# A change to a kernel

A Trainium2 kernel in raw Bass. Each change is traced through the code before it is run; then its result is given, and at the end why.

## The inputs

From the reference program:

~~~python
kernel_name = 'mk_decoder_postln_d1_seqx_r2_e2dfc6'
~~~

The reference program's inputs, by name, type and shape:

~~~text
x: float32 [2, 2048, 512]
ctx_1024: float32 [2, 77, 512]
mask_Bx1x1xS2_ff0: float32 [2, 1, 1, 77]
L0_attn_Wqkv: float32 [1536, 512]
L0_attn_Wout: float32 [512, 512]
L0_attn_bout: float32 [512]
L0_xattn_Wq: float32 [512, 512]
L0_xattn_bq: float32 [512]
L0_xattn_Wk: float32 [512, 512]
L0_xattn_bk: float32 [512]
L0_xattn_Wv: float32 [512, 512]
L0_xattn_bv: float32 [512]
L0_xattn_Wo: float32 [512, 512]
L0_xattn_bo: float32 [512]
L0_ffn_w1: float32 [8, 512, 256]
L0_ffn_b1: float32 [8, 256]
L0_ffn_w2: float32 [8, 256, 512]
L0_ffn_b2: float32 [8, 512]
L0_ffn_centroids: float32 [8, 512]
L0_ffn_w_route: float32 [8, 512]
~~~

## The kernel

This version passes the check below. Parts that the changes do not touch are left out, as marked.

~~~python
from contextlib import ExitStack
import concourse.bass as bass
from concourse import mybir
F32, F16, BF16 = mybir.dt.float32, mybir.dt.float16, mybir.dt.bfloat16
ALU, ACT, AX = mybir.AluOpType, mybir.ActivationFunctionType, mybir.AxisListType
B, T, D, H, DH = 2, 2048, 512, 16, 32
S2 = 77
E, DE = 8, 256
N = B * T
P = 128
KT = D // P
HG = P // DH
NG = H // HG
CH = 512
NC = N // CH
CPB = T // CH
TT = CH // P
# ... lines 18 to 20 left out
XS = 32.0
WS = 512.0
UN = 1.0 / (XS * WS)
QK = XS * XS
MASKED = -1e30
TERMS = ((0, 0), (1, 0), (0, 1))
class Count:
    def __init__(self, nc, stack, name, per):
        self.sem, self.per = stack.enter_context(nc.semaphore(name)), per
    def lead(self, engine, made=0):
        engine.sem_inc(self.sem, self.per - made)
    def at(self, lap, k):
        return (lap + 1) * self.per + k + 1
def sems(nc, stack, name, n):
    return [stack.enter_context(nc.semaphore(f"{name}{s}")) for s in range(n)]
# ... lines 36 to 39 left out
def stored_at(n):
    return 16 * n + 1
def project(nc, S, xT, wqkvT, ctxT, wk, wv, woutT, wq, wo, w1, w2, centroids, routeT, smalls, bk, bv,
            q_parts, k_parts, v_rows, w_parts, k_blocks, v_ctx):
    OT = 2 * KT
    PER = OT + TT
    NB, NQ, NV, NU = 8, 4, 2, 2
# ... lines 47 to 49 left out
    pieces = [(src.rearrange("(t p) n -> p t n", p=P), [half(part[:]) for part in S[name]], None)
# ... lines 51 to 71 left out
    with ExitStack() as stack:
        sb = lambda *a: stack.enter_context(nc.sbuf_tensor(*a))
        sem = lambda name: stack.enter_context(nc.semaphore(name))
        w_raw = sb("w_raw", [P, KT, 3 * D], F32)
        w_hi, w_lo = sb("w_hi", [P, KT, 3 * D], F16), sb("w_lo", [P, KT, 3 * D], F16)
        x_raw = sb("x_raw", [P, NU, KT, CH], F32)
        x_hi, x_lo = sb("x_hi", [P, NU, KT, CH], F16), sb("x_lo", [P, NU, KT, CH], F16)
        qk_out = sb("qk_out", [P, NQ, 2, CH], F16)
        v_out = sb("v_out", [P, NV, D], F32)
        raw = sb("piece_raw", [P, RAWS, KT * D], F32)
        cut = sb("piece_cut", [P, RAWS, 2, KT * D], F16)
        ctx = sb("ctx", [P, KT, KVC], F32)
        blocks = sb("blocks", [P, B, NG, HG * S2], F32)
# ... lines 85 to 111 left out
        def _(sp):
# ... lines 113 to 140 left out
            for u in range(NC):
                for o in range(OT):
                    k = u * OT + o
                    sp.wait_ge(dve_took, taken(NUMBER["qk", u, o])[1])
                    parts = q_parts if o < KT else k_parts
                    f = (o % KT) * P
                    sp.dma_start(parts[:, f:f + P, u * CH:(u + 1) * CH].rearrange("s p n -> p s n"),
# ... lines 148 to 192 left out
        def _(act):
            def weights(n):
                act.wait_ge(w_loaded[n], 16)
                cols = slice(n * D, (n + 1) * D)
                nc.scalar.activation(w_hi[:, :, cols], w_raw[:, :, cols], ACT.Copy, scale=WS).then_inc(w_hi_ready, 1)
            def split_x(u):
# ... lines 199 to 201 left out
                nc.scalar.activation(x_hi[:, u % NU], x_raw[:, u % NU], ACT.Copy, scale=XS).then_inc(x_hi_ready, 1)
            def split_piece(n):
# ... lines 204 to 207 left out
                nc.scalar.activation(piece_parts(n)[0], raw[:, n % RAWS], ACT.Copy, scale=WS).then_inc(piece_hi, 1)
# ... lines 209 to 212 left out
            for u in range(NC):
                for o in range(OT):
# ... lines 215 to 218 left out
                    nc.scalar.activation(qk_out[:, k % NQ, 0], prod[:, n % NB], ACT.Copy,
                                         scale=UN * XS).then_inc(hi_ready, 1)
# ... lines 221 to 227 left out
                if u == CTX:
                    act.wait_ge(cleared, 1)
                    act.wait_ge(ctx_loaded, 48)
                    for g in range(NG):
                        n = NUMBER["key", u, g]
                        act.wait_ge(prod_ready, n + 1)
                        for h in range(HG):
                            rows = slice(h * DH, (h + 1) * DH)
                            last = nc.scalar.activation(
                                blocks[rows, :, g, h * S2:(h + 1) * S2],
                                prod[rows, n % NB, 0:KVC].rearrange("p (b s) -> p b s", b=B), ACT.Identity,
                                bias=bk_sb[rows, g:g + 1])
                        last.then_inc(act_took, 1)
        @block.vector
        def _(dve):
            def weights(n):
                dve.wait_ge(w_hi_ready, n + 1)
                cols = slice(n * D, (n + 1) * D)
                nc.vector.scalar_tensor_tensor(w_lo[:, :, cols], w_raw[:, :, cols], WS, w_hi[:, :, cols],
                                               ALU.mult, ALU.subtract).then_inc(w_lo_ready, 1)
            def split_x(u):
                dve.wait_ge(x_hi_ready, u + 1)
                nc.vector.scalar_tensor_tensor(x_lo[:, u % NU], x_raw[:, u % NU], XS, x_hi[:, u % NU],
                                               ALU.mult, ALU.subtract).then_inc(x_lo_ready, 1)
            def split_piece(n):
                dve.wait_ge(piece_hi, n + 1)
                hi, lo = piece_parts(n)
                nc.vector.scalar_tensor_tensor(lo, raw[:, n % RAWS], WS, hi, ALU.mult,
                                               ALU.subtract).then_inc(piece_lo, 1)
# ... lines 257 to 260 left out
            for u in range(NC):
                for o in range(OT):
                    k, n = u * OT + o, NUMBER["qk", u, o]
                    dve.wait_ge(hi_ready, k + 1)
                    nc.vector.scalar_tensor_tensor(qk_out[:, k % NQ, 1], prod[:, n % NB], UN * XS, qk_out[:, k % NQ, 0],
                                                   ALU.mult, ALU.subtract).then_inc(dve_took, 1)
# ... lines 267 to 270 left out
                for j in range(TT):
# ... lines 272 to 275 left out
                    nc.vector.tensor_scalar(v_out[:, k % NV], prod[:, n % NB], UN, None, ALU.mult).then_inc(dve_took, 1)
# ... lines 277 to 279 left out
                if u == 2:
                    dve.wait_ge(norm_ready, 1)
                    nc.vector.tensor_scalar(cent[:], cent[:], cent_rn[:], None, ALU.mult).then_inc(cent_ready, 1)
# ... lines 283 to 289 left out
                if u == CENT:
# ... lines 291 to 296 left out
                    nc.vector.tensor_scalar(S["route_p"][0][:], route_raw[:], WS, None,
                                            ALU.mult).then_inc(route_ready, 1)
                    dve.wait_ge(route_ready, 1)
                    nc.vector.scalar_tensor_tensor(S["route_p"][1][:], route_raw[:], WS, S["route_p"][0][:], ALU.mult,
                                                   ALU.subtract).then_inc(route_ready, 1)
        @block.tensor
        def _(pe):
            def product(n):
                if n >= NB:
                    who, count = taken(n - NB)
                    pe.wait_ge(act_took if who == "act" else dve_took, count)
# ... lines 308 to 346 left out
def self_attention(nc, S, x_rows, q_parts, k_parts, v_rows, o_parts, inv_rows):
    NR = 3 * DH
    NM = NR + 2
    GROUPS = B * NG
    LAPS = GROUPS // 2
    KU = [(c, kt) for c in range(CPB) for kt in range((c + 1) * TT)]
    VU = [(c, kt, h) for c, kt in KU for h in range(HG)]
    AUX = []
    for c in range(CPB):
        AUX += [("max", c, (j, h, s)) for j in range(TT) for h in range(HG) for s in range(c + 1)] + [("rows", c, None)]
    NKU, NVU, NAUX = len(KU), len(VU), len(AUX)
# ... lines 358 to 361 left out
    RING = 3
# ... lines 363 to 376 left out
    SCALE = DH ** -0.5 / QK
    LAST_TILE = [max(n for n, k in enumerate(KU) if k[0] == c) for c in range(CPB)]
    CHUNK_OF = {t: c for c, t in enumerate(LAST_TILE)}
    def schedule():
        off = lambda c, kt: max(kt - c * TT, 0) * P
        steps = [0.06 + 0.6 * (CH - off(c, kt)) / CH for c, kt, _ in VU]
        busy = [0.0] * NVU
        for t in LAST_TILE:
            busy[(t * HG + HG - 1 + INVERTED) % NVU] += 0.2
        cost = []
        for what, c, unit in AUX:
            if what == "rows":
# ... lines 389 to 392 left out
        rate = (sum(cost) + sum(busy)) / sum(steps)
        ends = [sum(cost[:n + 1]) for n in range(NAUX)]
        spent = [sum(rate * a - b for a, b in zip(steps[:u], busy[:u])) for u in range(NVU + 1)]
        def done(u, lead):
            t = spent[u % NVU] + lead + (u // NVU) * ends[-1]
            laps, rest = divmod(t, ends[-1])
            return int(laps) * NAUX + sum(e <= rest + 1e-9 for e in ends)
        lead = 0.0
        starts = [min(n for n, v in enumerate(VU) if v[0] == c) for c in range(CPB)]
        turns = [n for n, x in enumerate(AUX) if x[0] == "rows"]
        while any(done(starts[c] - READY, lead) <= turns[c] for c in range(CPB)):
            lead += 0.2
        most = 0
        out = []
        for u in range(NVU + 1):
            most = max(most, done(u, lead))
            out.append(most)
        out[NVU] = out[0] + NAUX
        return out
    DONE = schedule()
    def done_by(p):
        return DONE[p % NVU] + p // NVU * NAUX
# ... lines 415 to 428 left out
    def unit_at(s, lag, first, end):
        p = s - lag
        return None if (first is not None and p < first) or (end is not None and p >= end) else p
    def tile_at(s, lag, first, end):
        p = unit_at(s, lag, first, end)
        return p // HG if p is not None and p % HG == HG - 1 else None
    def chunk_at(s, lag, first, end):
        k = tile_at(s, lag, first, end)
        return k // NKU * CPB + CHUNK_OF[k % NKU] if k is not None and k % NKU in CHUNK_OF else None
    AHEAD = AUX.index(("rows", 0, None)) + 10
    def aux_at(s, first, end):
        if first is not None:
            reached = [AHEAD + (done_by(TAIL) - AHEAD) * n // TAIL for n in (s, s + 1)]
        else:
            reached = done_by(s), done_by(s + 1)
        return [n for n in range(*reached) if end is None or n < 2 * NAUX]
    with ExitStack() as stack:
        sb = lambda *a: stack.enter_context(nc.sbuf_tensor(*a))
        ps = lambda *a: stack.enter_context(nc.psum_tensor(*a))
        q_pair = [sb(f"q_pair{a}", [NM, HG, T], F16) for a in range(2)]
        k_pair = [sb(f"k_pair{a}", [NM, HG, T], F16) for a in range(2)]
        v_sb = [sb(f"v_sb{a}", [P, T // P, P], F32) for a in range(2)]
        probs = sb("probs", [P, NP, HG, CH], F32)
        total = sb("total", [P, 2, HG, CH], F32)
# ... lines 453 to 465 stand in the diff
        inv = sb("inv", [P, 2, CH], F32)
        o_sb = sb("o_sb", [P, CH], F32)
        o_out = sb("o_out", [P, 2, 2, CH], F16)
        st_ps = ps("st_ps", [P, RING, CH], F32)
        s_ps = ps("s_ps", [P, RING, CH], F32)
        o_ps = ps("o_ps", [P, CH], F32)
        den_ps = ps("den_ps", [P, CH], F32)
        made, const_ready, factors_ready = (stack.enter_context(nc.semaphore(s)) for s in
                                            ("made", "const_ready", "factors_ready"))
        qk_loaded = [sems(nc, stack, f"qk_loaded{a}_", CPB) for a in range(2)]
        v_loaded = sems(nc, stack, "v_loaded", 2)
        o_stored = sems(nc, stack, "o_stored", 2)
        rows_moved = sems(nc, stack, "rows_moved", 2)
        den_moved, inv_stored, inv_loaded = (stack.enter_context(nc.semaphore(s)) for s in
                                             ("den_moved", "inv_stored", "inv_loaded"))
        st_ready = Count(nc, stack, "st_ready", 2 * NVU)
        exp_done = Count(nc, stack, "exp_done", 2 * NVU)
        pv_done = Count(nc, stack, "pv_done", 2 * NKU)
        den_ready = Count(nc, stack, "den_ready", 2 * CPB)
        o_taken = Count(nc, stack, "o_taken", 2 * CPB)
        den_taken = Count(nc, stack, "den_taken", 2 * CPB)
        added = Count(nc, stack, "added", 2 * len(ADDS))
# ... lines 488 to 494 stand in the diff
        split_done = Count(nc, stack, "split_done", 2 * CPB)
        block = stack.enter_context(nc.Block())
        @block.gpsimd
        def _(pool):
            nc.gpsimd.memset(ones[:], 1.0).then_inc(made, 1)
            nc.gpsimd.memset(ident_f[:], 0.0).then_inc(made, 1)
            nc.gpsimd.memset(future_f[:], 0.0).then_inc(made, 1)
            pool.wait_ge(made, 3)
            nc.gpsimd.affine_select(out=ident_f[:], in_=ident_f[:], compare_op=ALU.not_equal, fill=1.0, base=0,
                                    pattern=[[-1, P]], channel_multiplier=1).then_inc(made, 1)
            for n, sign in enumerate((1, -1)):
                nc.gpsimd.affine_select(out=future_f[:, n], in_=future_f[:, n], compare_op=ALU.is_ge, fill=MASKED,
# ... lines 507 to 515 stand in the diff
            pool.wait_ge(factors_ready, 2)
            added.lead(pool)
            scaled.lead(pool)
            split_done.lead(pool)
            def step(i, s, first, end):
                k = tile_at(s, 1, first, end)
                if k is not None and k % NKU in ADDS:
                    c, n = KU[k % NKU][0], adds_upto(k) - 1
                    starts = k % NKU == POOLED[c][1]
                    pool.wait_ge(exp_done.sem, exp_done.at(i, HG * k + HG - 1))
                    off = max(KU[k % NKU][1] - c * TT, 0) * P
                    summed = total[:, c % 2]
# ... lines 528 to 533 left out
                    last = nc.gpsimd.tensor_tensor(summed[:, :, off:], other[:, :, off:], probs[:, k % NP, :, off:],
                                                   ALU.add)
                    if starts and off:
                        last = nc.gpsimd.tensor_copy(summed[:, :, 0:off], other[:, :, 0:off])
                    last.then_inc(added.sem, 1)
                c = chunk_at(s, SCALED, first, end)
                if c is not None:
                    pool.wait_ge(inv_loaded, 16 * (2 * CPB * i + c + 1))
                    pool.wait_ge(split_done.sem, split_done.at(i, c - 1))
                    nc.gpsimd.tensor_tensor(o_sb[:], o_raw[:, c % 2], inv[:, c % 2],
                                            ALU.mult).then_inc(scaled.sem, 1)
                c = chunk_at(s, LOWER, first, end)
                if c is not None:
                    pool.wait_ge(o_hi_done.sem, o_hi_done.at(i, c))
                    nc.gpsimd.tensor_tensor(o_out[:, c % 2, 1], o_sb[:], o_out[:, c % 2, 0],
                                            ALU.subtract).then_inc(split_done.sem, 1)
            laps(pool, step)
        @block.sync
        def _(sp):
            def load(g, a, c):
                b, f = g // NG, (g % NG) * P
                cols = bass.ds(b * T + c * CH, CH)
                for pair, parts, order in ((k_pair[a], k_parts, (0, 0, 1)), (q_pair[a], q_parts, (0, 1, 0))):
                    for r, part in enumerate(order):
                        sp.dma_start(pair[r * DH:(r + 1) * DH, :, c * CH:(c + 1) * CH],
                                     parts[part, bass.ds(f, P), cols].rearrange("(h p) n -> p h n", p=DH)).then_inc(
                                         qk_loaded[a][c], 16)
                if c == 0:
                    sp.dma_start(v_sb[a][:], v_rows[bass.ds(b * T, T), bass.ds(f, P)].rearrange(
                        "(t p) f -> p t f", p=P)).then_inc(v_loaded[a], 16)
            def turn(i, n):
                c = n // NAUX * CPB + AUX[n % NAUX][1]
                sp.wait_ge(s_read.sem, s_read.at(i, n))
# ... lines 567 to 573 stand in the diff
                        turn(i, n)
                if end is not None and s == TAIL:
                    for a in range(2):
                        sp.wait_ge(o_stored[a], stored_at(CPB * (LAPS - 1)))
                    load_rows(sp, S, x_rows, o_parts, 0)
                for c in range(CPB):
                    k = tile_at(s, REFILLED[c], first, end)
                    if k is not None and k % NKU == NKU - 1 and (end is None or k < 0):
                        sp.wait_ge(pv_done.sem, pv_done.at(i, k))
                        load(2 * i + k // NKU + 2, k // NKU % 2, c)
                c = chunk_at(s, DEN_MOVED, first, end)
                if c is not None:
                    sp.wait_ge(den_taken.sem, den_taken.at(i, c))
                    sp.dma_start(inv_small[:, c % 2], den[0:P:DH, c % 2]).then_inc(den_moved, 16)
                c = chunk_at(s, INV_STORED, first, end)
                if c is not None:
                    sp.wait_ge(recips.sem, recips.at(i, c))
                    sp.dma_start(inv_rows[c % 2].rearrange("h (a b) -> (h a) b", b=CH // DH),
                                 inv_small[:, c % 2]).then_inc(inv_stored, 16)
                c = chunk_at(s, INV_LOADED, first, end)
                if c is not None:
                    sp.wait_ge(inv_stored, 16 * (2 * CPB * i + c + 1))
                    sp.dma_start(inv[:, c % 2], inv_rows[c % 2].rearrange("h (a n) -> h a n", a=1).broadcast_to(
                        [HG, DH, CH])).then_inc(inv_loaded, 16)
                c = chunk_at(s, STORED, first, end)
                if c is not None:
# ... lines 600 to 602 left out
                    sp.dma_start(o_parts[:, bass.ds(f, P), bass.ds(b * T + c % CPB * CH, CH)].rearrange(
                        "s p n -> p s n"), o_out[:, c % 2]).then_inc(o_stored[c % 2], 16)
            start_stored(sp, o_stored, rows_moved)
            for c in range(CPB):
                load(0, 0, c)
            for n in range(AHEAD):
                if AUX[n][0] == "rows":
                    turn(0, n)
            for c in range(CPB):
                if REFILLED[c] <= TAIL:
                    load(1, 1, c)
            laps(sp, step)
            for a in range(2):
                sp.wait_ge(o_stored[a], stored_at(CPB * LAPS))
                sp.wait_ge(rows_moved[a], stored_at(2 * CPB * LAPS))
        @block.scalar
        def _(act):
            exp_done.lead(act)
# ... lines 621 to 627 stand in the diff
                    off = max(kt - c * TT, 0) * P
                    k = p // HG
                    act.wait_ge(st_ready.sem, st_ready.at(i, p))
                    if h == 0:
                        act.wait_ge(pv_done.sem, pv_done.at(i, k - NP))
                        act.wait_ge(added.sem, added.at(i, adds_upto(k - NP) - 1))
                    nc.scalar.activation(probs[:, k % NP, h, off:], st_ps[:, p % (2 * NVU) % RING, off:], ACT.Exp,
                                         scale=SCALE).then_inc(exp_done.sem, 1)
                c = chunk_at(s, TAKEN[0], first, end)
                if c is not None:
                    act.wait_ge(pv_done.sem, pv_done.at(i, c // CPB * NKU + LAST_TILE[c % CPB]))
                    act.wait_ge(scaled.sem, scaled.at(i, c - 2))
                    nc.scalar.activation(o_raw[:, c % 2], o_ps[:], ACT.Copy).then_inc(o_taken.sem, 1)
                c = chunk_at(s, TAKEN[1], first, end)
                if c is not None:
                    act.wait_ge(den_ready.sem, den_ready.at(i, c))
                    nc.scalar.activation(den[:, c % 2], den_ps[:], ACT.Copy, scale=1.0 / XS).then_inc(den_taken.sem, 1)
                c = chunk_at(s, UPPER, first, end)
                if c is not None:
# ... lines 647 to 656 stand in the diff
                slot = n % (2 * NAUX) % RING
# ... lines 658 to 678 stand in the diff
                c = chunk_at(s, INVERTED, first, end)
                if c is not None:
                    dve.wait_ge(den_moved, 16 * (2 * CPB * i + c + 1))
                    nc.vector.reciprocal(inv_small[:, c % 2], inv_small[:, c % 2]).then_inc(recips.sem, 1)
            for n in range(AHEAD):
                aux(0, n)
            laps(dve, step)
        @block.tensor
        def _(pe):
            for count in (st_ready, pv_done, den_ready, s_ready):
                count.lead(pe)
            def aux(i, n):
                what, c, unit = AUX[n % NAUX]
                k = n // NAUX * CPB + c
                slot, a = n % (2 * NAUX) % RING, k // CPB % 2
# ... lines 694 to 703 stand in the diff
                    pe.wait_ge(qk_loaded[a][c], 6 * 16 * (i + k // (2 * CPB) + 1))
                width = CH if s < c else (j + 1) * P
                q0 = c * CH + j * P
                diagonal = s == c
                last = nc.tensor.matmul(s_ps[:, slot, 0:width], q_pair[a][0:NR, h, q0:q0 + P],
                                        k_pair[a][0:NR, h, s * CH:s * CH + width], start=True, stop=not diagonal)
                if diagonal:
                    last = nc.tensor.matmul(s_ps[:, slot, width - P:width], ident[:], future[:, 0],
                                            start=False, stop=True)
                last.then_inc(s_ready.sem, 1)
            def scores(i, p):
                c, kt, h = VU[p % NVU]
                a, slot = p // NVU % 2, p % (2 * NVU) % RING
                if kt == h == 0:
                    k = p // NVU * CPB + c
                    pe.wait_ge(rows_moved[k % 2], stored_at(2 * (CPB * i + k // 2 + 1)))
                off = max(kt - c * TT, 0) * P
                pe.wait_ge(exp_done.sem, exp_done.at(i, before(p, RING, 2 * NVU)))
                diagonal = kt >= c * TT
                last = nc.tensor.matmul(st_ps[:, slot, off:], k_pair[a][:, h, kt * P:(kt + 1) * P],
                                        q_pair[a][:, h, c * CH + off:(c + 1) * CH], start=True, stop=not diagonal)
                if diagonal:
                    last = nc.tensor.matmul(st_ps[:, slot, off:off + P], ident[:], future[:, 1], start=False, stop=True)
                last.then_inc(st_ready.sem, 1)
            heads = [slice(h * DH, (h + 1) * DH) for h in range(HG)]
            def values(i, k):
                c, kt = KU[k % NKU]
                a, off = k // NKU % 2, max(kt - c * TT, 0) * P
                final = k % NKU == LAST_TILE[c]
                if kt == 0:
                    if c == 0:
                        pe.wait_ge(v_loaded[a], 16 * (i + k // (2 * NKU) + 1))
                    pe.wait_ge(o_taken.sem, o_taken.at(i, k // NKU * CPB + c - 1))
                pe.wait_ge(exp_done.sem, exp_done.at(i, HG * k + HG - 1))
                for h, out in enumerate(heads):
                    last = nc.tensor.matmul(o_ps[out, off:], v_sb[a][:, kt, out], probs[:, k % NP, h, off:],
# ... lines 740 to 760 left out
            def step(i, s, first, end):
                p = unit_at(s, 0, first, end)
                if p is not None:
                    scores(i, p)
                todo = aux_at(s, first, end)
                for n in todo[:1]:
                    aux(i, n)
                k = tile_at(s, VALUES, first, end)
                if k is not None:
                    values(i, k)
                k = tile_at(s, SUMS, first, end)
                if k is not None:
                    sums(i, k)
                c = chunk_at(s, TOTALS, first, end)
                if c is not None:
# ... lines 776 to 782 stand in the diff
            laps(pe, step)
def load_rows(sp, S, x_rows, o_parts, n):
    rows = bass.ds(n * CH, CH)
    sp.dma_start(S["x1"][:], x_rows[rows, :].rearrange("(j p) d -> p j d", p=P)).then_inc(S["x_loaded"], 16)
    sp.dma_start(S["oT"][:], o_parts[:, :, rows].rearrange("s (t p) n -> p s t n", p=P)).then_inc(S["oT_loaded"], 16)
def chains(nc, W, S, weights, x_rows, o_parts, mask, k_blocks, v_ctx, out):
    KS = HG * S2
    SCALE = DH ** -0.5
    USES = (["dve"] * TT + ["dve"] * TT + ["act"] * KT + ["dve"] * (TT * NG)
            + ["act"] * HG + (["act"] * HG + ["dve"]) * (NG - 1) + ["dve"] + ["dve"] * TT + ["dve"] * TT
            + ["dve"] + ["act"])
    AT_OUT, AT_T1, AT_Q = 0, TT, 2 * TT
    AT_S = AT_Q + KT
    AT_PV = AT_S + TT * NG
    AT_O = AT_PV + (HG + 1) * NG
    AT_TURN = [AT_PV + max(g * (HG + 1) - 1, 0) for g in range(NG)]
    AT_VAL = [AT_TURN[g + 1] + HG for g in range(NG - 1)] + [AT_O - 1]
# ... lines 800 to 818 left out
    x1T = W["work"][:, 0].bitcast(F16).rearrange("p (s t n) -> p s t n", s=2, t=KT)
    xq = W["work"][:, 1].rearrange("p (t n) -> p t n", t=KT)
    ident, power = W["ident"], W["power"]
    def turned(g):
        return W["work"][0:S2, g % 2].rearrange("p (h n) -> p h n", h=HG)
    def nth(uses, k):
        return uses[:k].count(uses[k])
    with ExitStack() as stack:
        sb = lambda *a: stack.enter_context(nc.sbuf_tensor(*a))
# ... lines 828 to 840 left out
        def count(name, per):
            return Count(nc, stack, name, 2 * per)
        def sem(name):
            return stack.enter_context(nc.semaphore(name))
# ... lines 845 to 847 left out
        c_ready = count("c_ready", NUSE)
        act_read = count("act_read", USES.count("act"))
        dve_read = count("dve_read", USES.count("dve"))
        hi_ready = count("hi_ready", TT + NG + TT)
        biased = count("biased", 2)
        summed, spread, varied = count("summed", 2 * TT), count("spread", 2 * TT), count("varied", 2)
        rooted = count("rooted", 2)
        normed = count("normed", 2 * TT)
        masked = count("masked", 1)
        smaxed, shifted, exped = count("smaxed", TT), count("shifted", TT), count("exped", TT)
        ssummed, inverted, probs_ready = count("ssummed", TT), count("inverted", TT), count("probs_ready", TT)
        squared, square_held, norm_rooted = count("squared", TT), count("square_held", 1), count("norm_rooted", 1)
        routed = count("routed", 13)
        gate_exped, gated = count("gate_exped", 1), count("gated", 1)
        f_ready = count("f_ready", NUNIT)
        gelu_done = count("gelu_done", 2 * E)
        h_hi, h_lo = count("h_hi", 2 * E), count("h_lo", 2 * E)
        added = count("acc_added", TT * (E + 1))
        summed3, spread3, varied3 = count("summed3", TT), count("spread3", TT), count("varied3", 1)
        rooted3, normed3 = count("rooted3", 1), count("normed3", TT)
        block = stack.enter_context(nc.Block())
        def at(c, i, u, k):
            return c.at(i, u * (c.per // 2) + k)
# ... lines 871 to 874 left out
        def program(chain, experts=None, finish=None):
            def slot(i, u, with_chain=True, with_experts=True):
# ... lines 877 to 884 left out
            return slot
        def run(engine, slot, weights_used=False):
            slot(-1, 1, with_experts=False)
            if weights_used:
                engine.wait_ge(w_loaded, 16 * len(weights))
            with engine.Fori(0, LOOPED) as i:
                slot(i, 0)
                slot(i, 1)
            slot(LOOPED, 0)
            slot(LOOPED, 1, with_chain=False)
        def lead(engine, chain_counts, expert_counts):
            for c in chain_counts:
                c.lead(engine, made=c.per // 2)
            for c in expert_counts:
                c.lead(engine)
        @block.sync
        def _(sp):
# ... lines 902 to 927 left out
            for s in stored:
                sp.wait_ge(s, stored_at(NC // 2))
        @block.gpsimd
        def _(pool):
            lead(pool, (biased, rooted, probs_ready, norm_rooted), (rooted3,))
# ... lines 933 to 935 left out
            def root(var, c, width):
                nc.gpsimd.tensor_tensor(var, var, power[:, 0:width], ALU.pow).then_inc(c.sem, 1)
            def chain(i, u, stage):
# ... lines 939 to 946 left out
                elif stage.startswith("scores"):
                    at_end = int(stage[-1])
                    for j in ([at_end - 1] if at_end else []) + ([at_end] if at_end == TT - 1 else []):
                        pool.wait_ge(inverted.sem, at(inverted, i, u, j))
                        nc.gpsimd.tensor_tensor(soft[:, j], soft[:, j], ssum[:, j, :].rearrange(
                            "p (h a) -> p h a", a=1).broadcast_to([P, H, S2]), ALU.mult).then_inc(probs_ready.sem, 1)
# ... lines 953 to 963 left out
        def _(act):
            lead(act, (act_read, hi_ready, exped, squared, gate_exped), (gelu_done,))
# ... lines 966 to 968 left out
            def chain(i, u, stage):
                p = parity(u)
                if stage in ("turn1", "turn2"):
                    k0, dst = (AT_T1, x1T) if stage == "turn1" else (AT_T2, x2T[p])
                    for j in range(TT):
                        bank = wait_product(i, u, k0 + j)
                        nc.scalar.activation(dst[:, 0, :, j * P:(j + 1) * P], bank.rearrange("p (t n) -> p t n", t=KT),
                                             ACT.Copy, scale=XS).then_inc(hi_ready.sem, 1)
                elif stage == "query":
                    for o in range(KT):
                        bank = wait_product(i, u, AT_Q + o)
                        nc.scalar.activation(xq[:, o], bank, ACT.Identity, bias=W["bq_sb"][:, o:o + 1],
                                             scale=UN).then_inc(act_read.sem, 1)
# ... lines 982 to 985 left out
                elif stage.startswith("probs"):
                    g = int(stage[-1])
                    for h in range(HG):
                        bank = wait_product(i, u, AT_TURN[g] + h)
                        nc.scalar.activation(turned(g)[:, h], bank[0:S2], ACT.Copy).then_inc(act_read.sem, 1)
                elif stage.startswith("pv"):
                    g = int(stage[-1])
                    bank = wait_product(i, u, AT_VAL[g])
                    nc.scalar.activation(oT[:, 0, g], bank, ACT.Copy, scale=XS).then_inc(hi_ready.sem, 1)
# ... lines 995 to 1000 left out
                elif stage == "gate":
# ... lines 1002 to 1004 left out
                    nc.scalar.activation(gT[p][:], bank[0:E].rearrange("e (j n) -> e j n", j=TT),
                                         ACT.Copy).then_inc(act_read.sem, 1)
            def experts(i, u, f, kind, e, j):
                if kind == "hidden":
# ... lines 1009 to 1011 left out
                    nc.scalar.activation(hidden[:, n % 2], fps[:, (u * NUNIT + f) % FB], ACT.Gelu,
                                         bias=W["b1_sb"][:, n:n + 1], scale=UN).then_inc(gelu_done.sem, 1)
            run(act, program(chain, experts))
        @block.vector
        def _(dve):
            lead(dve, (dve_read, summed, spread, varied, normed, masked, smaxed, shifted, ssummed, inverted,
# ... lines 1018 to 1021 left out
            def lo_part(i, u, k, hi_index, dst, hi):
# ... lines 1023 to 1026 left out
                nc.vector.scalar_tensor_tensor(dst, bank, XS, hi, ALU.mult, ALU.subtract).then_inc(dve_read.sem, 1)
            def spreads(rows, st, ag, rs, c, i, u, which, source, k0):
                c_sum, c_spread, c_var, _, _ = c
                for j in range(TT):
# ... lines 1031 to 1033 left out
                    nc.vector.bn_stats(st[:, j], rows[:, j]).then_inc(c_sum.sem, 1)
# ... lines 1035 to 1043 left out
            def norm(rows, ag, rs, c, i, u, which):
                c_root, c_norm = c[3:]
                dve.wait_ge(c_root.sem, at(c_root, i, u, which))
                for j in range(TT):
                    nc.vector.tensor_scalar(rows[:, j], rows[:, j], ag[:, j, 0:1], rs[:, j:j + 1], ALU.subtract,
                                            ALU.mult).then_inc(c_norm.sem, 1)
            chain_norm = (summed, spread, varied, rooted, normed)
            def softmax_start(i, u, j):
                for g in range(NG):
                    bank = wait_product(i, u, AT_S + j * NG + g)
                    nc.vector.scalar_tensor_tensor(
                        soft[:, j, g * HG:(g + 1) * HG], bank[:, 0:KS].rearrange("p (h s) -> p h s", h=HG), SCALE,
                        mask_sb[:].rearrange("p (a s) -> p a s", a=1).broadcast_to([P, HG, S2]), ALU.mult,
                        ALU.add).then_inc(dve_read.sem, 1)
                dve.wait_ge(dve_read.sem, at(dve_read, i, u, nth(USES, AT_S + j * NG + NG - 1)))
                nc.vector.reduce_max(smax[:, j], soft[:, j], AX.X).then_inc(smaxed.sem, 1)
                dve.wait_ge(smaxed.sem, at(smaxed, i, u, j))
                nc.vector.tensor_tensor(soft[:, j], soft[:, j], smax[:, j].rearrange("p (h a) -> p h a", a=1)
                                        .broadcast_to([P, H, S2]), ALU.subtract).then_inc(shifted.sem, 1)
            def softmax_end(i, u, j):
                dve.wait_ge(exped.sem, at(exped, i, u, j))
                nc.vector.reduce_sum(ssum[:, j], soft[:, j], AX.X).then_inc(ssummed.sem, 1)
                dve.wait_ge(ssummed.sem, at(ssummed, i, u, j))
                nc.vector.reciprocal(ssum[:, j], ssum[:, j]).then_inc(inverted.sem, 1)
            def chain(i, u, stage):
                p = parity(u)
                if stage == "out":
                    dve.wait_ge(biased.sem, at(biased, i, u, 0))
                    for j in range(TT):
                        bank = wait_product(i, u, AT_OUT + j)
                        nc.vector.scalar_tensor_tensor(x1[:, j], bank, UN, x1[:, j], ALU.mult,
# ... lines 1075 to 1082 left out
                elif stage.startswith("scores"):
                    j = int(stage[-1])
                    if j == 0:
                        dve.wait_ge(kv_loaded, 48 * (chunk(i, u) + 1))
                        nc.vector.tensor_scalar(mask_sb[:], mask_sb[:], NEG, None, ALU.mult).then_inc(masked.sem, 1)
# ... lines 1088 to 1096 left out
                elif stage == "out2":
                    dve.wait_ge(biased.sem, at(biased, i, u, 1))
                    dve.wait_ge(stored[p], stored_at(i + u))
                    for j in range(TT):
                        bank = wait_product(i, u, AT_O + j)
                        nc.vector.scalar_tensor_tensor(x2[p][:, j], bank, UN, x1[:, j], ALU.mult,
# ... lines 1103 to 1110 left out
                elif stage == "route":
# ... lines 1112 to 1116 left out
                    nc.vector.scalar_tensor_tensor(weight[:], bank[:, :, 0:E], UN, wide(rnorm[:]), ALU.mult,
                                                   ALU.mult).then_inc(routed.sem, 1)
                    dve.wait_ge(routed.sem, at(routed, i, u, 0))
                    half = TT // 2
                    nc.vector.scalar_tensor_tensor(logit[:, 0:half], bank[:, 0:half, E:2 * E], UN, weight[:, 0:half],
                                                   ALU.mult, ALU.add).then_inc(routed.sem, 1)
                    dve.wait_ge(routed.sem, at(routed, i, u, 1))
                    nc.vector.scalar_tensor_tensor(logit[:, half:], bank[:, half:, E:2 * E], UN, weight[:, half:],
                                                   ALU.mult, ALU.add).then_inc(dve_read.sem, 1)
# ... lines 1126 to 1134 left out
                    nc.vector.tensor_tensor(logit[:], logit[:], top[:, :, 0:1].broadcast_to([P, TT, E]),
                                            ALU.subtract).then_inc(routed.sem, 1)
                elif stage == "gate":
                    dve.wait_ge(gate_exped.sem, at(gate_exped, i, u, 0))
                    nc.vector.tensor_tensor(weight[:], weight[:], chosen[:], ALU.mult).then_inc(routed.sem, 1)
                    dve.wait_ge(routed.sem, at(routed, i, u, 9))
                    nc.vector.reduce_sum(gsum[:], weight[:], AX.X).then_inc(routed.sem, 1)
# ... lines 1142 to 1145 left out
                    nc.vector.tensor_tensor(gates[:], weight[:], wide, ALU.mult).then_inc(routed.sem, 1)
                    nc.vector.scalar_tensor_tensor(gates_un[p][:], weight[:], UN, wide, ALU.mult,
                                                   ALU.mult).then_inc(gated.sem, 1)
            def experts(i, u, f, kind, e, j):
                bank = fps[:, (u * NUNIT + f) % FB]
                q = u
                if kind == "hidden":
# ... lines 1153 to 1157 left out
                    nc.vector.tensor_scalar(hT[:, 0, e % 2, j], hidden[:, n % 2], XS, None,
                                            ALU.mult).then_inc(h_hi.sem, 1)
                    dve.wait_ge(h_hi.sem, at(h_hi, i, u, n))
                    nc.vector.scalar_tensor_tensor(hT[:, 1, e % 2, j], hidden[:, n % 2], XS, hT[:, 0, e % 2, j],
                                                   ALU.mult, ALU.subtract).then_inc(h_lo.sem, 1)
# ... lines 1163 to 1166 left out
                else:
                    dve.wait_ge(added.sem, at(added, i, u, e * TT + j))
                    nc.vector.scalar_tensor_tensor(x2[q][:, j], bank, gates_un[q][:, j, e:e + 1], x2[q][:, j],
                                                   ALU.mult, ALU.add).then_inc(added.sem, 1)
# ... lines 1171 to 1174 left out
            gated.lead(dve, made=1)
            run(dve, program(chain, experts, finish))
        @block.tensor
        def _(pe):
            lead(pe, (c_ready,), (f_ready,))
# ... lines 1180 to 1195 left out
            def product(bank, lhs, rhs, tiles):
                steps = [(t, a, b) for t in range(tiles) for a, b in TERMS]
                for n, (t, a, b) in enumerate(steps):
                    last = nc.tensor.matmul(bank, lhs(a, t), rhs(b, t), start=(n == 0), stop=(n == len(steps) - 1))
                return last
            def chain(i, u, stage):
# ... lines 1202 to 1237 left out
                elif stage.startswith("probs"):
                    g = int(stage[-1])
                    pe.wait_ge(probs_ready.sem, at(probs_ready, i, u, TT - 1))
                    for h in range(HG):
                        bank = chain_bank(i, u, AT_TURN[g] + h)
                        for j in range(TT):
                            last = nc.tensor.transpose(bank[0:S2, j * P:(j + 1) * P], soft[:, j, g * HG + h], ident[:])
                        last.then_inc(c_ready.sem, 1)
                elif stage.startswith("pv"):
                    g = int(stage[-1])
                    bank = chain_bank(i, u, AT_VAL[g])
                    pe.wait_ge(act_read.sem, at(act_read, i, u, nth(USES, AT_TURN[g] + HG - 1)))
                    for h in range(HG):
                        f = (g * HG + h) * DH
                        last = nc.tensor.matmul(bank[h * DH:(h + 1) * DH], vals[:, f:f + DH], turned(g)[:, h],
# ... lines 1253 to 1283 left out
def layer(nc, x_rows, xT, ctxT, mask, wqkvT, woutT, bout, wq, bq, wk, bk, wv, bv, wo, bo, w1, b1, w2, b2, centroids,
          routeT, out):
    dram = lambda name, shape, dt: nc.dram_tensor(name, shape, dt).ap()
    q_parts, k_parts, o_parts = (dram(n, [2, D, N], F16) for n in ("q_parts", "k_parts", "o_parts"))
    v_rows = dram("v_rows", [N, D], F32)
    inv_rows = dram("inv_rows", [2, HG, CH], F32)
    w_parts = dram("w_parts", [2 * KT, P, 2, KT * D], F16)
    k_blocks, v_ctx = dram("k_blocks", [B, P, NG * HG * S2], F32), dram("v_ctx", [B, S2, D], F32)
    with ExitStack() as stack:
# ... lines 1293 to 1295 left out
        project(nc, S, xT, wqkvT, ctxT, wk, wv, woutT, wq, wo, w1, w2, centroids, routeT, smalls, bk, bv,
                q_parts, k_parts, v_rows, w_parts, k_blocks, v_ctx)
        self_attention(nc, S, x_rows, q_parts, k_parts, v_rows, o_parts, inv_rows)
        second_half(nc, S, x_rows, o_parts, mask, w_parts, k_blocks, v_ctx, out)
def lasting(nc, stack):
    S = {}
    for name, shape, dt in (("x1", [P, TT, D], F32), ("oT", [P, 2, KT, CH], F16), ("ident", [P, P], F32),
# ... lines 1303 to 1305 left out
    for name, shape in (("wout_p", [P, KT, D]), ("wq_p", [P, KT, D]), ("wo_p", [P, KT, D]),
                        ("route_p", [P, KT, 2 * E])):
        S[name] = [stack.enter_context(nc.sbuf_tensor(f"{name}_{s}", shape, F16)) for s in ("hi", "lo")]
# ... lines 1309 to 1311 left out
def second_half(nc, S, x_rows, o_parts, mask, w_parts, k_blocks, v_ctx, out):
    with ExitStack() as stack:
# ... lines 1314 to 1316 left out
        for name, shape in (("w1_p", [P, KT, E * DE]), ("w2_p", [P, FT, D])):
            W[name] = [stack.enter_context(nc.sbuf_tensor(f"{name}_{s}", shape, F16)) for s in ("hi", "lo")]
        resident("work", [P, 2, TT * D], F32)
        for name, shape, dt in (("x2", [P, TT, D], F32), ("x2T", [P, 2, KT, CH], F16)):
# ... lines 1321 to 1353 left out
~~~

## The check

Each version is built for the chip and then run in the instruction-level simulator with its race detector on. The run must end, and the outputs must be finite and agree with the reference within bounds. A version can fail by a data race, a semaphore race, a deadlock, NaN or inf, wrong values, a read of memory that it has not written, or a refusal by the build. The simulator fills memory that was never written with NaN and refuses most reads of bytes that still belong to an earlier tile.

## Change 1, to the kernel above

~~~diff
--- before.py
+++ after.py
@@ -453,13 +453,11 @@
         ones = sb("ones", [P, DH], F32)
         ident_f = sb("ident_f", [P, P], F32)
         ident = sb("ident_bf", [P, P], BF16)
-        ident16 = sb("ident16", [P, P], F16)
         future_f = sb("future_f", [P, 2, P], F32)
         future = sb("future", [P, 2, P], BF16)
         seg_max = sb("seg_max", [P, HG, TT, CPB], F32)
         row_max = sb("row_max", [P, HG, TT], F32)
-        max_parts = sb("max_parts", [P, 2, HG, TT], F16)
-        max_rows = sb("max_rows", [2 * HG, 2, CH], F16)
+        max_rows = sb("max_rows", [HG * TT, 2, 2, P], F16)
         o_raw = sb("o_raw", [P, 2, CH], F32)
         den = sb("den", [P, 2, CH], F32)
         inv_small = sb("inv_small", [P, 2, CH // DH], F32)
@@ -488,7 +486,7 @@
         s_ready = Count(nc, stack, "s_ready", 2 * NAUX)
         s_read = Count(nc, stack, "s_read", 2 * NAUX)
         max_ready = Count(nc, stack, "max_ready", 2 * CPB)
-        steps = Count(nc, stack, "steps", 2 * 2 * CPB)
+        upper_ready = Count(nc, stack, "upper_ready", 2 * CPB)
         recips = Count(nc, stack, "recips", 2 * CPB)
         scaled = Count(nc, stack, "scaled", 2 * CPB)
         o_hi_done = Count(nc, stack, "o_hi_done", 2 * CPB)
@@ -507,9 +505,8 @@
                                         base=0, pattern=[[-sign, P]], channel_multiplier=sign).then_inc(made, 1)
             pool.wait_ge(made, 6)
             nc.gpsimd.tensor_copy(ident[:], ident_f[:]).then_inc(const_ready, 1)
-            nc.gpsimd.tensor_copy(ident16[:], ident_f[:]).then_inc(const_ready, 1)
             nc.gpsimd.tensor_copy(future[:], future_f[:]).then_inc(const_ready, 1)
-            pool.wait_ge(const_ready, 3)
+            pool.wait_ge(const_ready, 2)
             nc.gpsimd.memset(k_pair[0][NR:NM], QK).then_inc(factors_ready, 1)
             pool.wait_ge(factors_ready, 1)
             nc.gpsimd.memset(k_pair[1][NR:NM], QK).then_inc(factors_ready, 1)
@@ -567,7 +564,7 @@
                 at = c % CPB * CH
                 for part in range(2):
                     sp.dma_start(q_pair[c // CPB % 2][NR + part:NR + part + 1, :, at:at + CH],
-                                 max_rows[part * HG:(part + 1) * HG, c % 2]).then_inc(rows_moved[c % 2], 16)
+                                 max_rows[:, c % 2, part].rearrange("(h j) n -> h j n", h=HG)).then_inc(rows_moved[c % 2], 16)
             def step(i, s, first, end):
                 for n in aux_at(s, first, end):
                     if AUX[n % NAUX][0] == "rows":
@@ -621,7 +618,18 @@
             o_taken.lead(act)
             den_taken.lead(act)
             o_hi_done.lead(act)
+            upper_ready.lead(act)
+            def upper(i, n):
+                k = n // NAUX * CPB + AUX[n % NAUX][1]
+                slot = n % (2 * NAUX) % RING
+                act.wait_ge(s_ready.sem, s_ready.at(i, n))
+                act.wait_ge(rows_moved[k % 2], stored_at(2 * (CPB * i + k // 2)))
+                nc.scalar.activation(max_rows[:, k % 2, 0], s_ps[0:HG * TT, slot, 0:P], ACT.Copy,
+                                     scale=-1.0 / QK).then_inc(upper_ready.sem, 1)
             def step(i, s, first, end):
+                for n in aux_at(s, first, end):
+                    if AUX[n % NAUX][0] == "rows":
+                        upper(i, n)
                 p = unit_at(s, 0, first, end)
                 if p is not None:
                     c, kt, h = VU[p % NVU]
@@ -647,10 +655,13 @@
                     act.wait_ge(scaled.sem, scaled.at(i, c))
                     act.wait_ge(o_stored[c % 2], stored_at(CPB * i + c // 2))
                     nc.scalar.activation(o_out[:, c % 2, 0], o_sb[:], ACT.Copy).then_inc(o_hi_done.sem, 1)
+            for n in range(AHEAD):
+                if AUX[n][0] == "rows":
+                    upper(0, n)
             laps(act, step)
         @block.vector
         def _(dve):
-            for count in (s_read, max_ready, steps, recips):
+            for count in (s_read, max_ready, recips):
                 count.lead(dve)
             def aux(i, n):
                 what, c, unit = AUX[n % NAUX]
@@ -658,21 +669,17 @@
                 k = n // NAUX * CPB + c
                 dve.wait_ge(s_ready.sem, s_ready.at(i, n))
                 if what == "rows":
-                    dve.wait_ge(rows_moved[k % 2], stored_at(2 * (CPB * i + k // 2)))
-                    nc.vector.tensor_copy(max_rows[:, k % 2], s_ps[0:2 * HG, slot]).then_inc(s_read.sem, 1)
+                    dve.wait_ge(upper_ready.sem, upper_ready.at(i, k))
+                    nc.vector.scalar_tensor_tensor(max_rows[:, k % 2, 1], s_ps[0:HG * TT, slot, 0:P], -1.0 / QK,
+                                                   max_rows[:, k % 2, 0], ALU.mult,
+                                                   ALU.subtract).then_inc(s_read.sem, 1)
                     return
                 j, h, s = unit
                 width = CH if s < c else (j + 1) * P
                 nc.vector.reduce_max(seg_max[:, h, j, s:s + 1], s_ps[:, slot, 0:width], AX.X).then_inc(s_read.sem, 1)
                 if AUX[(n + 1) % NAUX][0] == "rows":
                     dve.wait_ge(s_read.sem, s_read.at(i, n))
-                    nc.vector.reduce_max(row_max[:], seg_max[:, :, :, 0:c + 1], AX.X).then_inc(steps.sem, 1)
-                    dve.wait_ge(steps.sem, steps.at(i, 2 * k))
-                    nc.vector.tensor_scalar(max_parts[:, 0], row_max[:], -1.0 / QK, None,
-                                            ALU.mult).then_inc(steps.sem, 1)
-                    dve.wait_ge(steps.sem, steps.at(i, 2 * k + 1))
-                    nc.vector.scalar_tensor_tensor(max_parts[:, 1], row_max[:], -1.0 / QK, max_parts[:, 0], ALU.mult,
-                                                   ALU.subtract).then_inc(max_ready.sem, 1)
+                    nc.vector.reduce_max(row_max[:], seg_max[:, :, :, 0:c + 1], AX.X).then_inc(max_ready.sem, 1)
             def step(i, s, first, end):
                 for n in aux_at(s, first, end):
                     aux(i, n)
@@ -694,10 +701,8 @@
                 pe.wait_ge(s_read.sem, s_read.at(i, before(n, RING, 2 * NAUX)))
                 if what == "rows":
                     pe.wait_ge(max_ready.sem, max_ready.at(i, k))
-                    for j in range(TT):
-                        last = nc.tensor.matmul(s_ps[0:2 * HG, slot, j * P:(j + 1) * P], max_parts[:, :, :, j],
-                                                ident16[:], start=(j == 0), stop=(j == TT - 1), skip_group_check=True)
-                    last.then_inc(s_ready.sem, 1)
+                    nc.tensor.transpose(s_ps[0:HG * TT, slot, 0:P], row_max[:].rearrange("p h j -> p (h j)"),
+                                        ident_f[:]).then_inc(s_ready.sem, 1)
                     return
                 j, h, s = unit
                 if j == h == s == 0:
@@ -776,7 +781,7 @@
                     totals(i, c)
                 for n in todo[1:]:
                     aux(i, n)
-            pe.wait_ge(const_ready, 3)
+            pe.wait_ge(const_ready, 2)
             for n in range(AHEAD):
                 aux(0, n)
             pe.wait_ge(factors_ready, 2)
~~~

### Trace

1. Hunks in order, facts only.
 - Buffers: `ident16` and `max_parts` go. `max_rows` becomes [16, 2, 2, 128] F16, 1024 bytes a partition instead of 2048.
 - Semaphores: `steps` goes, `upper_ready` (per 8) comes.
 - Pool: one `const_ready` increment less, waited value 3 to 2.
 - SP `turn`: the source becomes `max_rows[:, c % 2, part]`, viewed (h j) n as [4, 4, 128].
 - ACT: `upper` reads `s_ps[0:16, slot, 0:128]` and writes part 0. It is called in the AHEAD prologue and first in each step.
 - DVE: the rows branch waits for `upper_ready` and writes part 1. The statistic stops at `row_max` and increments `max_ready`.
 - PE: one fp32 transpose replaces four matmuls, and its `const_ready` wait is 2.

2. Constants. `ident_f` is read by PE for the first time. It is written by `memset` and `affine_select` before `pool.wait_ge(made, 6)`. The two `const_ready` copies come after that wait, and PE waits for 2, so both copies and everything before them precede the transpose. No printed line writes `ident_f` afterwards. The other printed `const_ready` wait, on Pool, is also 2, which is the new total.

3. Transpose operands. `row_max` is [128, 4, 4] F32, flattened to [128, 16]. The identity is [128, 128] F32 and the output is [16, 128] F32 in one 2 KiB bank of `s_ps`. Output partition 4h+j, column n, holds row_max[n, h, j]. TensorE reads SBUF and writes PSUM, and the dtypes match. For a finite maximum the identity product is that value. Only columns 0:128 of 16 partitions are written, and both readers take exactly those.

4. Are the values the same? Before, part 0 was f16(-max/QK) and part 1 the residual. Now ACT writes f16(-max/QK) from PSUM, and DVE computes `s_ps * (-1/QK) - part 0`. One PSUM input and one SBUF input are legal on VectorE, and both outputs are F16 in SBUF, so the narrow PSUM write rule is not touched. The numbers agree with the old form.

5. `row_max` reuse. Previously DVE alone used it. Can DVE overwrite it for chunk k+1 while PE reads it for k? DVE's rows branch for k first runs `dve.wait_ge(s_ready.sem, s_ready.at(i, n))`, met by the transpose's completion. The `reduce_max` for k+1 comes later in DVE order, so it is ordered. The removed `steps` waits ordered `row_max` to `max_parts`; that consumer has become PE, which waits for `max_ready.at(i, k)`. `seg_max` is rewritten by later segment reductions, again after the rows wait, which implies that `max_ready` was reached and the reading reduction had finished.

6. Counts. `upper_ready` starts with a lead of 8. For i=0, k=0 the wait is 8+0+1=9, met by the first `upper`. For k=3 it is 12, and for i=1, k=0 it is 17, after eight chunks. Each lap adds 8. ACT alone increments it. `max_ready` still receives one increment a chunk.

7. PSUM slot. ACT and DVE both read one bank, but DVE waits for `upper_ready`, incremented by the completed ACT instruction, so the reads do not overlap. PE reuses the slot on `s_read` of the last earlier item that used it, item n-3 except where the numbering by 2 * NAUX wraps. For a rows item `s_read` comes from DVE's read, after ACT's. Both readers are covered.

8. `max_rows` reuse. Chunk k=0 on ACT waits for `stored_at(0)`=1. Chunk 2 waits for `stored_at(2)`=33, two DMAs of 16 on that parity. Chunk 4 waits for 65. At i=1, k=0 the value is `stored_at(8)`=129, four chunks of that parity at two DMAs each. DVE no longer has this wait, but its `upper_ready` wait carries it. SP waits only for `s_read`; that increment follows DVE's write and, through `upper_ready`, ACT's write. Both parts are complete before the DMAs.

9. Deadlock through ACT's new wait? In the prologue PE produces rows item 16 after DVE's maxima for items 0 to 15. None of these needs an exponential, so ACT may block in `upper(0, 16)` and is released. In a steady step PE issues `scores` first, waiting for an earlier exponential and, at a chunk's first unit, for `rows_moved`, then `todo[:1]`. A rows item in `todo[1:]` comes after `values`, which needs exponentials of tiles VALUES steps back, while ACT blocks before its exponential of step s. With VALUES at least 1 those are issued. `values` for kt=0 also waits for `o_taken` of the previous chunk, issued by ACT at lag TAKEN[0]. Through that wait, a cycle needs that copy in the same step as a late rows item. The lag constants are left out, so this stays unproved but narrow.

10. Other chains. ACT puts `upper` before its `scaled` and `o_stored` waits. DVE's `aux` for a step therefore depends on ACT's start of that step, and the reciprocal follows. Pool's and SP's inverse chain hangs on earlier lags if INVERTED, SCALED and UPPER ascend, as their data flow demands. In the last lap SP, ACT, DVE and PE take the same `aux_at` list, so `upper` runs for the same items as PE and DVE.

11. The DMA source. `max_rows[:, c % 2, part]` has 16 partitions. The view has h stepping four rows, j stepping one row, n stepping one element. Flat order is (h, j, n), and the destination [1, 4, 512] walks h then j*128+n, 2048 elements on each side. Differing shapes of equal count already occur: `inv[:, c % 2]` [128, 512] takes [4, 32, 512]. The element mapping intended is right.

12. The partition step in dim 1 is the suspicious place. "DMA: Bandwidth & Descriptors" of the Trainium skill says that the DGE takes the partition from dim 0 only for an SBUF side, and that such a pattern builds and runs but mis-addresses. If carried as written, j=1 starts 512 F16 elements on, exactly past the 1024-byte row of `max_rows`, in whatever is allocated next, likely `o_raw`, unwritten on the first chunk. Against that, h=4 rows by 4 and j=1 row by 4 are exactly mergeable into one dim of 16 rows, and a simulator indexing flatly reads the intended partitions. The Trainium skill does not say whether the builder merges them or how the simulator resolves them. This doubt does not close.

13. Weighing. Synchronisation closes on printed lines, and layout and arithmetic agree. The riskiest new access is PE's read of `row_max` beside DVE's next write, closed by `dve.wait_ge(s_ready.sem, s_ready.at(i, n))`. Two doubts remain: first the split-partition DMA source, which if modelled strictly would show as a read of unwritten or foreign bytes on the first `turn`; then the hidden lags. Since the split view is one regular run of 16 partitions, a pass is forecast with moderate confidence.

Verdict before the run: it passes the check (chance of passing: 64 in 100).

### Result

The version was refused by the build.

~~~text
AssertionError: Cannot rearrange SBTensorHandle or PSumTensorHandle across different partitions
  line 1303, in layer: self_attention(nc, S, x_rows, q_parts, k_parts, v_rows, o_parts, inv_rows)
  line 548, in self_attention: @block.sync
  line 607, in _: turn(0, n)
  line 567, in turn: max_rows[:, c % 2, part].rearrange("(h j) n -> h j n", h=HG)).then_inc(rows_moved[c % 2], 16)
~~~

## Trying a fix

The build refuses `.rearrange("(h j) n -> h j n", h=HG)` in `turn`, at line 567, reached by `turn(0, n)` at line 607. `max_rows[:, c % 2, part]` is an SBUF operand of 16 partitions by 128 columns, and "(h j)" cuts its partition dimension into 4 by 4. Change 1 introduced this view. Step 12 doubted the place, but expected such a view to build. A repair has to give the DMA the same 2048 elements in order without a partition rearrangement. The plain slice already runs over partition 4h+j, then column n, and the destination runs over h, then j*128+n. `inv_small[:, c % 2]`, [128, 16], already takes `den[0:P:DH, c % 2]`, [4, 512], unviewed. Separate DMAs per head would change the `rows_moved` counts. The other printed SBUF rearrangements regroup only free dimensions.

~~~diff
--- before.py
+++ after.py
@@ -565,5 +565,5 @@
                 for part in range(2):
                     sp.dma_start(q_pair[c // CPB % 2][NR + part:NR + part + 1, :, at:at + CH],
-                                 max_rows[:, c % 2, part].rearrange("(h j) n -> h j n", h=HG)).then_inc(rows_moved[c % 2], 16)
+                                 max_rows[:, c % 2, part]).then_inc(rows_moved[c % 2], 16)
             def step(i, s, first, end):
                 for n in aux_at(s, first, end):
~~~

The refused call is gone, and both sides still hold 2048 elements in the same order, with two DMAs a chunk, so every count stands. The new risk is that the builder must match [16, 128] to [1, 4, 512] by itself; the `den` to `inv_small` copy needs the same kind of split and passes. The refusal may also have hidden a fault in the transpose or in the new wait on ACT, whose lags are partly left out. A pass is likely. Chance of passing: 79 in 100.

The patched version was refused by the build.

~~~text
ValueError: Unable to balance aps with more than 3 dims for APs q_pair0 and max_rows with shapes [1, 4, 4, 128] and [16, 1, 1, 128]; aps [[8192, 1], [2048, 4], [128, 4], [1, 128]] and [[512, 16], [1, 1], [1, 1], [1, 128]]
  line 1303, in layer: self_attention(nc, S, x_rows, q_parts, k_parts, v_rows, o_parts, inv_rows)
  line 548, in self_attention: @block.sync
  line 607, in _: turn(0, n)
  line 566, in turn: sp.dma_start(q_pair[c // CPB % 2][NR + part:NR + part + 1, :, at:at + CH],
~~~

### A second try, on top of the first

The first fault is gone, but its patch fell short: dropping the view left the split to the builder. At lines 566 and 567 it now has [1, 4, 512] in `q_pair0` and [16, 128] in `max_rows`. It splits 512 into 4 by 128 and keeps the single partition as a dim, giving [1, 4, 4, 128], four dims where three are allowed. Change 1 put head and query tile on 16 partitions, so each DMA needs one index fewer. One repair is to move one head at a time: four adjacent partitions, [4, 128], into [1, 4, 128], the rank that the old [4, 512] into [1, 4, 512] had. That makes 2 * HG, or 8, DMAs a chunk, so the `rows_moved` waits on ACT, PE and SP must count 8 in place of 2.

~~~diff
--- before.py
+++ after.py
@@ -564,6 +564,8 @@
                 at = c % CPB * CH
                 for part in range(2):
-                    sp.dma_start(q_pair[c // CPB % 2][NR + part:NR + part + 1, :, at:at + CH],
-                                 max_rows[:, c % 2, part]).then_inc(rows_moved[c % 2], 16)
+                    for h in range(HG):
+                        sp.dma_start(q_pair[c // CPB % 2][NR + part:NR + part + 1, h, at:at + CH].rearrange(
+                            "a (j n) -> a j n", j=TT),
+                                     max_rows[h * TT:(h + 1) * TT, c % 2, part]).then_inc(rows_moved[c % 2], 16)
             def step(i, s, first, end):
                 for n in aux_at(s, first, end):
@@ -612,5 +614,5 @@
             for a in range(2):
                 sp.wait_ge(o_stored[a], stored_at(CPB * LAPS))
-                sp.wait_ge(rows_moved[a], stored_at(2 * CPB * LAPS))
+                sp.wait_ge(rows_moved[a], stored_at(2 * HG * CPB * LAPS))
         @block.scalar
         def _(act):
@@ -624,5 +626,5 @@
                 slot = n % (2 * NAUX) % RING
                 act.wait_ge(s_ready.sem, s_ready.at(i, n))
-                act.wait_ge(rows_moved[k % 2], stored_at(2 * (CPB * i + k // 2)))
+                act.wait_ge(rows_moved[k % 2], stored_at(2 * HG * (CPB * i + k // 2)))
                 nc.scalar.activation(max_rows[:, k % 2, 0], s_ps[0:HG * TT, slot, 0:P], ACT.Copy,
                                      scale=-1.0 / QK).then_inc(upper_ready.sem, 1)
@@ -722,5 +724,5 @@
                 if kt == h == 0:
                     k = p // NVU * CPB + c
-                    pe.wait_ge(rows_moved[k % 2], stored_at(2 * (CPB * i + k // 2 + 1)))
+                    pe.wait_ge(rows_moved[k % 2], stored_at(2 * HG * (CPB * i + k // 2 + 1)))
                 off = max(kt - c * TT, 0) * P
                 pe.wait_ge(exp_done.sem, exp_done.at(i, before(p, RING, 2 * NVU)))
~~~

Each DMA now has three dims at most, with 512 elements on both sides in the order j, n, and only a free dimension is regrouped. Eight increments of 16 a chunk match the three printed waits: 129 after the first chunk of a parity, 2049 at the end. The risks are a wait on `rows_moved` in a left-out line, and a fault in the transpose or the lags that no run has reached yet. A pass is more likely than not. Chance of passing: 78 in 100.

The patched version passed the check.

The patched version passes, though it was not run on a chip. The patch cures the fault and keeps the transpose and ACT's `upper`. It gives up the two DMAs a chunk for eight. One DMA per query tile, from `max_rows[j:HG * TT:TT, c % 2, part]`, looks possible but is untried.

## Why change 1 failed

The first rule comes from the build: a rearrange of an `SBTensorHandle` or `PSumTensorHandle`, as the message names them, may not divide its partition dimension. The page "DMA: Bandwidth & Descriptors" gives the ground for it, since an SBUF-side pattern takes its partition from dim 0 only, but says that such a view builds and runs; here the build refuses it. Before the change the source slice `max_rows[part * HG:(part + 1) * HG, c % 2]` had one head on each partition, so nothing had to be split.

The second rule also comes from the build: once both sides of a DMA are matched, the pattern may have at most three dims. In the destination the heads lie T = 2048 elements apart while a chunk is CH = 512 wide, so head and column cannot merge, and the source's query tile then needs a dim of its own. With the destination's single partition, which the builder keeps as a dim of size 1, that makes the four dims of the message. The copy from `den` to `inv_small` stays within the limit, with 4, 32 and 16, so it was no precedent for the first try.

On a chip. The build refuses this version, so no program exists and nothing reaches a chip.

The trace in hindsight. Step 12 stopped at the right expression and cited the dim 0 rule. It then supposed that the two dims might be merged because they form one regular run of 16 partitions, and step 13 turned that supposition into a pass. Merging and mis-addressing were weighed, a refusal never was. The shape `[HG * TT, 2, 2, P]` with the leading `:` showed before any run that the partitions were being divided.

The comparison in step 11 is true of differing shapes of equal count, but it is no precedent for dividing partitions: in the load of `inv`, the split and broadcast shape belongs to the DRAM tensor `inv_rows`, while the SBUF side stays whole. Nor does an equal count of 2048 show that the two sides match within three dims.

The counts in steps 6 and 8 recount correctly for two DMAs a chunk. The doubt about lags in step 9 was not tested by the version traced, because the build stopped first. The patched version keeps the same lags and the same order of `upper` in ACT's step, and its run met no deadlock, so that doubt did not come true in the check.

To carry over. When a change adds a `rearrange` to an SBUF or PSUM tensor, check whether it divides dim 0. A split such as `(h j) n -> h j n` over partitions was refused here even though its rows form one regular run. For a DMA, then count the dims that both sides need together, with a kept dim of size 1 among them: dropping the view is not enough where the match takes more than three.
